# A change to a kernel

A Trainium2 kernel in raw Bass. Each change is traced through the code before it is run; then its result is given, and at the end why.

## The inputs

From the reference program:

~~~python
kernel_name = 'mk_lm_tower_d1_tok_ids512_r4_daef56'
~~~

The reference program's inputs, by name, type and shape:

~~~text
x: int32 [16, 256]
fside_BS_position: float32 [16, 256]
L0_tok_embeddings: float32 [3072, 128]
L0_tok_centers: float32 [3072]
L0_tok_log_variances: float32 [3072]
L0_attn_W_DQ: float32 [128, 64]
L0_attn_W_UQ: float32 [64, 256]
L0_attn_W_QR: float32 [64, 256]
L0_attn_W_DKV: float32 [128, 128]
L0_attn_W_UK: float32 [128, 64]
L0_attn_W_UV: float32 [128, 128]
L0_attn_W_KR: float32 [128, 64]
L0_attn_W_VR: float32 [128, 512]
L0_attn_W_O: float32 [512, 128]
L0_attn_q_ln_w: float32 [64]
L0_attn_kv_ln_w: float32 [128]
L0_attn_q_head_norm_w: float32 [64]
L0_attn_k_head_norm_w: float32 [64]
L0_ffn_w1: float32 [64, 128, 256]
L0_ffn_b1: float32 [64, 256]
L0_ffn_w2: float32 [64, 256, 128]
L0_ffn_b2: float32 [64, 128]
L0_ffn_router_w: float32 [128, 64]
L0_ffn_router_b: float32 [64]
~~~

## The kernel

This version passes the check below. Parts that the changes do not touch are left out, as marked.

~~~python
from contextlib import ExitStack
from dataclasses import dataclass
import numpy as np
import concourse.bass as bass
from concourse import mybir
F32 = mybir.dt.float32
F32R = mybir.dt.float32r
I32 = mybir.dt.int32
ACT = mybir.ActivationFunctionType
ALU = mybir.AluOpType
AX = mybir.AxisListType
P = 128
BATCH, SEQ, DIM = 16, 256, 128
TOKENS = BATCH * SEQ
TILES = TOKENS // P
# ... lines 16 to 27 left out
MASKED = -1.0e30
# ... lines 29 to 39 left out
BLOCKS = 24
HALVES = 2
SLOTS = 128
HALF_SLOTS = BLOCKS * SLOTS
HALF_TILES = TILES // HALVES
SLOT_TILES = HALVES * HALF_SLOTS // P
SPILL = HALVES * HALF_SLOTS
ROWS = SPILL + TOKENS
QUAD = 4
HRING = 3
LOADS_OF_HALF = HALF_SLOTS // P // QUAD
STORES_OF_HALF = LOADS_OF_HALF // HRING
# ... lines 52 to 54 left out
NH = HEADS + KV
LOW_AT, MIDDLE_AT, HIGH_AT = 34816, 53760, 135680
LATE_AT, TABLE_AT = 201984, 214272
def after(eng, sem, value):
    if not isinstance(value, int) or value > 0:
        eng.wait_ge(sem, value)
def hold(eng, sem, value):
    eng.wait_ge(sem, value)
    if not isinstance(value, int):
        eng.nop(nofuse=True)
def chain(eng, sem, done):
    count = [done]
    def mark(instruction):
        instruction.then_inc(sem, 1)
        count[0] = count[0] + 1
    def settle():
        hold(eng, sem, count[0])
    def link(instruction):
        mark(instruction)
        settle()
    return mark, settle, link
def chained(eng, sem, done):
    return chain(eng, sem, done)[2]
def repeat(eng, step, n, body=2):
# ... lines 79 to 85 left out
def lm_tower(nc, tok, pos, emb, centers, logvar, w_dq, w_uq, w_qr, w_dkv, w_uk, w_uv, w_kr, w_vr, w_o,
             q_ln, kv_ln, q_hn, k_hn, w1, b1, w2, b2, router_rev, router_b_rev, rope_cos, rope_sin, out):
    comb_rows = nc.dram_tensor("comb_rows", [EXPERTS, TOKENS], F32, kind="Internal").ap()
    by_slot = nc.dram_tensor("by_slot", [ROWS, P], F32, kind="Internal").ap()
    early_rows = nc.dram_tensor("early_rows", [HALF_SLOTS, DIM], F32, kind="Internal").ap()
    late_rows = nc.dram_tensor("late_rows", [HALF_SLOTS + TOKENS // HALVES, DIM], F32, kind="Internal").ap()
    mixed_rows = (early_rows, late_rows)
    with ExitStack() as whole:
        scattered = [whole.enter_context(nc.semaphore(f"scattered{k}")) for k in range(HALVES)]
        rows_back = [whole.enter_context(nc.semaphore(f"rows_back{q}")) for q in range(TILES // QUAD)]
        def keep(name, shape, dt=F32):
            return whole.enter_context(nc.sbuf_tensor(name, shape, dt))
        h = keep("h", [P, TILES, DIM])
        ident = keep("ident", [P, P])
# ... lines 100 to 102 left out
        ones = keep("ones", [P, P])
        with ExitStack() as attention:
            def part(name, shape, dt=F32):
                return attention.enter_context(nc.sbuf_tensor(name, shape, dt))
# ... lines 107 to 122 left out
            wsum = part("wsum", [P, TILES])
            rsum = part("rsum", [P, TILES])
            source = part("source", [P, TILES], I32)
            mixed = part("mixed", [P, HRING, QUAD, DIM])
            stored = [attention.enter_context(nc.semaphore(f"mixed_stored{k}")) for k in range(HRING)]
            w_loaded = attention.enter_context(nc.semaphore("w_loaded"))
            late_s = Place(nc, LATE_AT)("late_s", [P, SLOT_TILES // HALVES, P])
            late_in = [attention.enter_context(nc.semaphore(f"late_in{k}")) for k in range(LOADS_OF_HALF)]
            with ExitStack() as tower:
                flag = tower.enter_context(nc.sbuf_tensor("flag", [1, 1], I32))
                e = embed_buffers(nc, tower)
                npos = tower.enter_context(nc.sbuf_tensor("npos", [P, TILES], F32))
                def load_weights(sp):
                    return load_attention(sp, w, w_loaded, w_dq, w_uq, w_qr, w_dkv, w_uk, w_uv, w_kr, w_vr, w_o,
# ... lines 137 to 146 stand in the diff
                rms = mid.enter_context(nc.sbuf_tensor("rms", [P, TILES, NH], F32))
                qkn = mid.enter_context(nc.sbuf_tensor("qkn", [P, 2, NH, HD], F32))
                v_s = mid.enter_context(nc.sbuf_tensor("v_s", [P, 2, 2, KV * HD], F32))
                q_t = mid.enter_context(nc.sbuf_tensor("q_t", [P, 2, GROUP, P], F32))
                k_t = mid.enter_context(nc.sbuf_tensor("k_t", [P, 2, SEQ], F32))
                neg_max = mid.enter_context(nc.sbuf_tensor("neg_max", [P, 4, HEADS], F32))
                rowsum = mid.enter_context(nc.sbuf_tensor("rowsum", [P, 4, HEADS], F32))
                rinv = mid.enter_context(nc.sbuf_tensor("rinv", [P, 4, HEADS], F32))
                rms_ready = mid.enter_context(nc.semaphore("rms_ready"))
                res_added = mid.enter_context(nc.semaphore("res_added"))
                tile_copied = mid.enter_context(nc.semaphore("tile_copied"))
                low = Place(nc, LOW_AT)
                middle = Place(nc, MIDDLE_AT)
                high = Place(nc, HIGH_AT)
# ... lines 161 to 165 left out
                gelu_out = high("gelu_out", [P, 4, HIDDEN // P, GT])
                weighed = high("weighed", [P, 2, GT])
                y_sum = high("y_sum", [P, SWEEPS, GROUPS, GT])
                loader = ExpertLoads(f, comb_t, comb_rows, w1, b1, w2, b2)
# ... lines 170 to 177 stand in the diff
                route(block, router, qk_normed, y_ready, mv_copied, comb_t, comb_rows, f, loader)
                experts(nc, block, mid, middle, high, h, ident, x_hi, x_lo, f, loader, b_t, gelu_out, weighed, y_sum,
                        router, out)
def load_attention(sp, w, loaded, w_dq, w_uq, w_qr, w_dkv, w_uk, w_uv, w_kr, w_vr, w_o, q_ln, kv_ln, q_hn, k_hn,
                   rope_cos, rope_sin):
    def load(to, source):
        sp.dma_start(to, source).then_inc(loaded, 16)
# ... lines 185 to 212 left out
def embed_buffers(nc, ctx):
    def sb(name, shape):
        return ctx.enter_context(nc.sbuf_tensor(name, shape, F32))
# ... lines 216 to 220 left out
def slot_rows(half, i):
    first = half * HALF_SLOTS + i * QUAD * P
    return slice(first, first + QUAD * P)
def load_slots(sp, by_slot, half, gauss_s, slots_in):
    for i in range(LOADS_OF_HALF):
        sp.dma_start(gauss_s[:, i * QUAD:(i + 1) * QUAD, :],
                     by_slot[slot_rows(half, i), :].rearrange("(p s) d -> p s d", p=P)).then_inc(slots_in[i], 16)
def store_mixed(sp, mixed, rows, i, stored):
# ... lines 229 to 235 stand in the diff
        def sb(name, shape, dt=F32):
            return ctx.enter_context(nc.sbuf_tensor("b_" + name, shape, dt))
        def sem(name):
            handle = ctx.enter_context(nc.semaphore("b_" + name))
            numbers.append(handle.num)
            return handle
# ... lines 242 to 251 left out
        edge_diag = sb("edge_diag", [BLOCKS, 3, BLOCKS])
        zeros = sb("zeros", [P, P])
        earlier = sb("earlier", [P, P])
# ... lines 255 to 258 left out
        tokpos = sb("tokpos", [P, 3, TILES])
        own = sb("own", [P, BLOCKS, TILES])
# ... lines 261 to 273 left out
        top_a = sb("top_a", [P, QUAD, 8])
        top_b = sb("top_b", [P, TILES, 8])
# ... lines 276 to 281 stand in the diff
        gauss_s = sb("gauss_s", [P, SLOT_TILES // HALVES, P])
        gauss_t = sb("gauss_t", [P, 2, QUAD * P])
        ps_g = ctx.enter_context(nc.psum_tensor("b_ps_g", [P, 4, 512], F32))
        ps_a = ctx.enter_context(nc.psum_tensor("b_ps_a", [P, 512], F32))
        ps_b = ctx.enter_context(nc.psum_tensor("b_ps_b", [P, 512], F32))
        ps_turned = ctx.enter_context(nc.psum_tensor("b_ps_turned", [P, 512], F32))
# ... lines 288 to 301 left out
        edges_spread = sem("edges_spread")
# ... lines 303 to 306 left out
        counted = sem("counted")
# ... lines 308 to 315 left out
        slots_in = [sem(f"slots_in{k}") for k in range(LOADS_OF_HALF)]
        turned = sem("turned")
        copied = sem("copied")
# ... lines 319 to 324 stand in the diff
        def load_flag(eng, name):
            eng.wait_ge(flag_ready, 1)
# ... lines 327 to 333 stand in the diff
        def _(sp):
            sp.dma_start(tok_rows[:], tok.rearrange("b (t p) -> (b t) p", p=P)).then_inc(rows_in, 16)
            sp.dma_start(pos_rows[:], pos.rearrange("b (t p) -> (b t) p", p=P)).then_inc(rows_in, 16)
            sp.dma_start(tok_all[:], tok.rearrange("(a b) s -> a (b s)", a=1).broadcast_to([BLOCKS, TOKENS])
# ... lines 338 to 341 left out
            sp.dma_start(by_slot[0:SPILL, :].rearrange("(s p) d -> p s d", p=P),
                         zeros[:].unsqueeze(1).broadcast_to([P, SLOT_TILES, P])).then_inc(cleared, 16)
            sp.dma_start(table[:], emb.rearrange("(c p) d -> p c d", p=P)).then_inc(table_in, 16)
            load_weights(sp)
            for to, row in ((e["cent"], centers), (e["neg_prec"], logvar)):
                sp.dma_start(to[:], row.rearrange("(a n) -> a n", a=1).broadcast_to([P, CENTERS])
                             ).then_inc(wide_in, 16)
            sp.dma_start(mixed_rows[1][HALF_SLOTS:, :].rearrange("(t p) d -> p t d", p=P),
                         zeros[:].unsqueeze(1).broadcast_to([P, HALF_TILES, P])).then_inc(spare_cleared, 16)
            sp.wait_ge(scattered[0], 16 * HALF_TILES)
            load_slots(sp, by_slot, 0, gauss_s, slots_in)
# ... lines 353 to 360 stand in the diff
        def _(pool):
            pool.memset(ident[:], 0.0).then_inc(consts, 1)
            pool.memset(ones[:], 1.0).then_inc(consts, 1)
            pool.memset(zeros[:], 0.0).then_inc(consts, 1)
            pool.iota(block_col[:], pattern=[[0, 1]], base=0, channel_multiplier=1,
# ... lines 366 to 371 left out
            pool.affine_select(out=ident[:], in_=ident[:], compare_op=ALU.not_equal, fill=1.0, base=0,
                               pattern=[[-1, P]], channel_multiplier=1).then_inc(masks, 1)
            pool.affine_select(out=earlier[:], in_=ones[:], compare_op=ALU.is_gt, fill=0.0, base=0,
                               pattern=[[1, P]], channel_multiplier=-1).then_inc(masks, 1)
            pool.affine_select(out=goes_on[:].rearrange("p b (a t) -> p (b a) t", a=HALVES),
                               in_=ones[:, 0:1].unsqueeze(2).broadcast_to([P, BLOCKS * HALVES, HALF_TILES]),
                               compare_op=ALU.is_gt, fill=0.0, base=0,
                               pattern=[[0, BLOCKS * HALVES], [1, HALF_TILES]],
                               channel_multiplier=0).then_inc(masks, 1)
# ... lines 381 to 386 stand in the diff
                pool.wait_ge(chosen, t + 1)
                pool.indirect_dma_start(by_slot, bass.IndirectOffsetOnAxis(ap=dest[:, t:t + 1], axis=0),
                                        gauss[:, t, :], None).then_inc(scattered[t // HALF_TILES], 16)
            pool.drain()
            load_flag(pool, "pool")
        @block.scalar
        def _(act):
            act.wait_ge(blocks_in, 32)
            act.activation(block_exp[:], blocks[:, 1, :], ACT.Exp, scale=-1.0).then_inc(block_expd, 1)
            def squares(q):
                act.wait_ge(gathered, q + 1)
                if q >= 2:
                    act.wait_ge(z_ready, q - 1)
                for k in range(QUAD):
                    t = q * QUAD + k
                    last = act.activation(square[:, q % 2, k, :], of_tile(q, k)[:, 0:P], ACT.Square,
                                          bias=npos[:, t:t + 1])
                last.then_inc(squared, 1)
            def exponentials(q):
                act.wait_ge(z_ready, q + 1)
                act.activation(gauss[:, q * QUAD:(q + 1) * QUAD, :], z[:, q % 2], ACT.Exp).then_inc(gauss_ready, 1)
            def copy_turned(i):
                act.wait_ge(turned, i + 1)
                if i >= 2:
                    act.wait_ge(mixed_ready, i - 1)
                act.activation(gauss_t[:, i % 2], ps_turned[:], ACT.Copy).then_inc(copied, 1)
            def copy_mixed(i):
                act.wait_ge(mixed_ready, i + 1)
                if i >= HRING:
                    act.wait_ge(stored[i % HRING], 16 * (i // HRING))
                act.activation(mixed[:, i % HRING].rearrange("p s d -> p (s d)"), ps_mixed[:], ACT.Copy
# ... lines 418 to 430 stand in the diff
            load_flag(act, "act")
        @block.vector
        def _(dve):
            mark, settle, link = chain(dve, step_done, 0)
            def over_blocks(of_tiles):
                return of_tiles.unsqueeze(1).broadcast_to([P, BLOCKS, TILES])
            def over_tiles(of_blocks):
                return of_blocks.unsqueeze(2).broadcast_to([P, BLOCKS, TILES])
# ... lines 439 to 445 left out
            dve.scalar_tensor_tensor(out=abs_rows[:], in0=tok_f[:], scalar=CHR_JUMP, in1=pos_rows[:],
                                     op0=ALU.mult, op1=ALU.add).then_inc(abs_ready, 1)
# ... lines 448 to 450 left out
            dve.scalar_tensor_tensor(out=first_rows[:], in0=tok_f[:], scalar=float(SLOTS), in1=low_f[:],
                                     op0=ALU.mult, op1=ALU.add).then_inc(first_ready, 1)
# ... lines 453 to 457 left out
            dve.tensor_scalar(npos[:], ps_a[:, TILES:2 * TILES], -1.0, None, ALU.mult).then_inc(npos_ready, 1)
# ... lines 459 to 473 left out
            dve.tensor_reduce(counts[:], own[:].rearrange("p b (a t) -> p (b a) t", a=HALVES), AX.X, ALU.add
                              ).then_inc(counted, 1)
# ... lines 476 to 497 left out
            link(dve.tensor_tensor(slot[:], slot[:], spill[:], ALU.add))
            dve.tensor_copy(dest[:], slot[:])
            for k in range(HALVES):
                half = slice(k * HALF_TILES, (k + 1) * HALF_TILES)
                last = dve.tensor_scalar(source[:, half], slot[:, half], float(-k * HALF_SLOTS), float(HALF_SLOTS - 1),
# ... lines 503 to 508 stand in the diff
                    dve.wait_ge(gauss_ready, q - 1)
                for k in (0, 2):
# ... lines 511 to 524 left out
                for k in tiles:
                    t = q * QUAD + k
                    dve.scalar_tensor_tensor(out=gauss[:, t, :], in0=z[:, b, k, :],
# ... lines 528 to 543 stand in the diff
                                          op1=ALU.max))
            dve.tensor_reduce(doubts[:], doubt[:], AX.X, ALU.max).then_inc(doubts_ready, 1)
            dve.wait_ge(chosen, TILES)
            link(dve.reciprocal(rsum[:], wsum[:]))
# ... lines 548 to 551 left out
        def _(pe):
# ... lines 553 to 557 left out
            pe.transpose(ps_a[:, 2 * TILES:3 * TILES], first_rows[:], ident[0:TILES, 0:TILES]).then_inc(pos_turned, 1)
# ... lines 559 to 564 left out
                    last = pe.matmul(of_tile(q, k), is_block[:, t * P:(t + 1) * P],
                                     blocks[:].rearrange("b a j -> b (a j)"), start=True, stop=True)
                last.then_inc(gathered, 1)
# ... lines 568 to 574 stand in the diff
            for q in range(1, QUADS):
                gather(q)
            def turn(i):
# ... lines 578 to 582 left out
            def mix(i):
                pe.wait_ge(copied, i + 1)
                after(pe, mixed_copied, i)
                for s in range(QUAD):
                    last = pe.matmul(ps_mixed[:, s * DIM:(s + 1) * DIM], gauss_t[:, i % 2, s * P:(s + 1) * P],
# ... lines 588 to 593 stand in the diff
                    turn(i + 1)
                else:
                    pe.wait_ge(doubts_ready, 1)
                    pe.matmul(ps_a[0:1, 3 * TILES:3 * TILES + 1], doubts[:], ones[:, 0:1], start=True, stop=True
                              ).then_inc(flag_summed, 1)
                mix(i)
# ... lines 600 to 606 stand in the diff
    with ExitStack() as ctx:
        def sb(name, shape, dt=F32):
            return ctx.enter_context(nc.sbuf_tensor("g_" + name, shape, dt))
        def sem(name):
            return signals.enter_context(nc.semaphore("g_" + name))
# ... lines 612 to 616 left out
        wsum = sb("wsum", [P, RING])
        rsum = sb("rsum", [P, RING])
# ... lines 619 to 632 left out
        rows_out = sem("rows_out")
        def engine_program(eng, name, body):
            with eng.If(flag_of[name] > 0):
# ... lines 636 to 642 stand in the diff
                if in_range(t, TILES):
                    after(act, chosen, t - (RING - 1))
                    act.activation(z[:, r, :], cent[:], ACT.Square, bias=npos[:, bass.ds(t, 1)]).then_inc(squared, 1)
# ... lines 646 to 649 left out
            def copy_out(t, k):
                if in_range(t, TILES):
                    act.wait_ge(turned, t * PARTS + (k + 1))
                    after(act, product, (t - 1) * PARTS + (k + 1))
                    act.activation(gauss_t[:, k], ps_t[k][:], ACT.Copy).then_inc(copied, 1)
# ... lines 655 to 659 left out
            def body(act):
                act.activation(neg_prec[:], neg_prec[:], ACT.Exp, scale=-1.0).then_inc(prec_exp, 1)
                repeat(act, step, TILES, RING)
# ... lines 663 to 671 stand in the diff
            def step(t, r):
# ... lines 673 to 684 stand in the diff
            def select(t, r):
                link = chained(dve, sel_step, t * 5)
                hold(dve, gauss_ready, t + 1)
# ... lines 688 to 696 left out
            def step(t, r):
# ... lines 698 to 700 left out
                if in_range(done, TILES):
                    link = chained(dve, fin_step, done)
                    link(dve.reciprocal(rsum[:, ro:ro + 1], wsum[:, ro:ro + 1]))
                    dve.wait_ge(product, (done + 1) * PARTS)
                    dve.tensor_scalar(h[:, done, :], ps_h[:, ro % 2, 0:DIM], rsum[:, ro:ro + 1], None, ALU.mult
                                      ).then_inc(tile_done, 1)
# ... lines 707 to 712 stand in the diff
                dve.tensor_scalar(neg_prec[:], neg_prec[:], -0.5, None, ALU.mult).then_inc(prec, 1)
                repeat(dve, step, TILES, RING)
# ... lines 715 to 717 left out
        @block.tensor
        def _(pe):
# ... lines 720 to 739 left out
                    multiply(t - 1, (r - 1) % 2, k)
            def body(pe):
# ... lines 742 to 754 stand in the diff
    RES_COLS = C_COLS - C_KR
    KR_AT, RES_AT = slice(0, KV * DR), slice(KV * DR, RES_COLS)
    KV_COLS = KV * (DN + HD)
    SS_KV, SS_Q = 2 * P, 2 * P + QUAD
    with ExitStack() as ctx:
        def sb(name, shape, dt=F32):
            return ctx.enter_context(nc.sbuf_tensor("p_" + name, shape, dt))
        def sem(name):
            return signals.enter_context(nc.semaphore("p_" + name))
# ... lines 764 to 822 left out
        def both(n):
            first = tile_of(n)
# ... lines 825 to 827 left out
        def square(act, n):
            if in_range(n, TILES):
                act.wait_ge(roped, n + 2)
                after(act, head_sums, n - 2)
                act.activation(sq[:, n % 4:n % 4 + 2], qk[:, both(n)], ACT.Square).then_inc(squared, 2)
# ... lines 833 to 841 left out
        def head_means(dve, q):
            if in_range(q, QUADS):
                b = q % 2
                dve.wait_ge(head_sums, (q + 1) * QUAD)
                dve.scalar_tensor_tensor(out=hs[:, b, :, 0:HEADS], in0=hs[:, b, :, 0:HEADS], scalar=1.0 / HD,
                                         in1=eps_q[:, b].unsqueeze(2).broadcast_to([P, QUAD, HEADS]),
                                         op0=ALU.mult, op1=ALU.add)
                dve.tensor_scalar(hs[:, b, :, HEADS:NH], hs[:, b, :, HEADS:NH], 1.0 / HD, RMS_EPS, ALU.mult,
                                  ALU.add).then_inc(hs_ready, 1)
        def head_rms(dve, q):
            if in_range(q, QUADS):
                dve.wait_ge(h_rooted, q + 1)
# ... lines 854 to 873 stand in the diff
                if in_range(q, QUADS):
                    act.wait_ge(var_ready, q + 1)
                    act.activation(x_root[:, q % 2], var_eps[:, q % 2], ACT.Sqrt).then_inc(x_rooted, 1)
            def norm_x(q):
                if in_range(q, QUADS):
                    act.wait_ge(ln_ready, q + 1)
                    after(act, x_turned, q)
                    for k in range(QUAD):
                        last = act.activation(xn[:, k, :], h[:, q * QUAD + k, :], ACT.Identity,
                                              scale=rstd[:, q % 2, k:k + 1], bias=shift[:, q % 2, k:k + 1])
                    last.then_inc(x_normed, 1)
            def copy_x(q):
                if in_range(q, QUADS):
                    act.wait_ge(x_turned, q + 1)
                    act.activation(x_t[:, q % 2], ps_xkv[:], ACT.Copy).then_inc(x_copied, 1)
            def copy_c(q):
                if in_range(q, QUADS):
                    act.wait_ge(c_ready, q + 1)
                    after(act, ss_ready, q)
                    act.activation(ckv_sq[:], ps_xkv[:], ACT.Square)
                    act.activation(cq_sq[:], ps_cqs[:, 0:2 * P], ACT.Square)
                    act.activation(cq_t[:, q % 2], ps_cqs[:, 0:2 * P], ACT.Copy)
                    act.activation(ckv_t[:, q % 2], ps_xkv[:], ACT.Copy).then_inc(c_copied, 1)
            def root_kv(q):
                if in_range(q, QUADS):
                    act.wait_ge(kv_mean_ready, q + 1)
                    act.activation(kv_root[:], kv_mean[:], ACT.Sqrt).then_inc(kv_rooted, 1)
            def copy_tile(n):
                if in_range(n, TILES):
# ... lines 903 to 909 left out
                    act.wait_ge(res_added, n + 1)
                    act.activation(qk[:, t, HEADS:NH, 0:DN], k_nope, ACT.Copy, scale=rms_of)
                    act.activation(qk[:, t, HEADS:NH, DN:HD], k_rope, ACT.Copy)
                    act.activation(v_all[:, t, :], ps_rkv[:, b, RES_COLS:RES_COLS + KV_COLS][:, V_AT], ACT.Copy,
                                   scale=rms_of).then_inc(tile_copied, 1)
            def copy_late_turned(i):
                act.wait_ge(late_turned, i + 1)
                if i >= 2:
                    act.wait_ge(late_mixed, i - 1)
                act.activation(late_t[:, i % 2], ps_q[:, 1 + i % 2, :], ACT.Copy).then_inc(late_t_copied, 1)
            def copy_late_mixed(i):
                act.wait_ge(late_mixed, i + 1)
                act.wait_ge(stored[i % HRING], 16 * (STORES_OF_HALF + i // HRING))
                act.activation(mixed[:, i % HRING].rearrange("p s d -> p (s d)"), ps_rkv[:, 1 + i % 2, :], ACT.Copy
                               ).then_inc(late_copied, 1)
# ... lines 925 to 941 stand in the diff
                copy_c(s)
                root_heads(act, s - 2)
                copy_tile(first + 2)
                copy_tile(first + 3)
                root_x(s + 2)
                copy_x(s + 1)
# ... lines 948 to 952 left out
        def _(dve):
            mark, settle, link = chain(dve, dve_step, 0)
            def statistics(q):
                if in_range(q, QUADS):
                    b, at = q % 2, slice(q * QUAD, (q + 1) * QUAD)
                    dve.wait_ge(rows_back[q], 16 * QUAD)
# ... lines 959 to 985 left out
            def residual(n):
                if in_range(n, TILES):
                    t = tile_of(n)
                    dve.wait_ge(products, n + 1)
                    dve.scalar_tensor_tensor(out=h[:, t, :], in0=h[:, t, :], scalar=rsum[:, t:t + 1],
                                             in1=ps_rkv[:, n % SLOTS_OF, RES_AT], op0=ALU.mult, op1=ALU.add
                                             ).then_inc(res_added, 1)
            def rotate(n):
                if in_range(n, TILES):
# ... lines 995 to 999 left out
                    dve.wait_ge(tile_copied, n + 2)
# ... lines 1001 to 1005 left out
                    dve.tensor_tensor(pair[:, :, :, DN:HD], turned_cos[:], turned_sin[:], ALU.add).then_inc(roped, 2)
# ... lines 1007 to 1011 left out
            dve.wait_ge(w_loaded, 16 * LOADS_OF_ATTENTION)
# ... lines 1013 to 1028 left out
            for s in range(1, QUADS + 1):
                first = (s - 1) * QUAD
# ... lines 1031 to 1046 left out
        def _(pe):
            pe.wait_ge(w_loaded, 16 * LOADS_OF_ATTENTION)
# ... lines 1049 to 1052 left out
            def turn_late(i):
                pe.wait_ge(late_in[i], 16)
                after(pe, late_t_copied, i - 1)
                for s in range(QUAD):
                    last = pe.transpose(ps_q[:, 1 + i % 2, s * P:(s + 1) * P], late_s[:, i * QUAD + s, :], ident[:])
                last.then_inc(late_turned, 1)
            def mix_late(i):
                pe.wait_ge(late_t_copied, i + 1)
                after(pe, late_copied, i - 1)
                for s in range(QUAD):
# ... lines 1063 to 1068 stand in the diff
                                 stop=(j == GROUP - 1))
            last.then_inc(m_ready, 1)
            def turn_x(q):
                if in_range(q, QUADS):
                    pe.wait_ge(x_normed, q + 1)
                    after(pe, c_copied, q)
                    for k in range(QUAD):
                        last = pe.transpose(ps_xkv[:, k * P:(k + 1) * P], xn[:, k, :], ident[:])
                    last.then_inc(x_turned, 1)
            def latents(q):
                if in_range(q, QUADS):
                    pe.wait_ge(x_copied, q + 1)
                    after(pe, kv_mean_ready, q)
                    for g in range(2):
                        pe.matmul(ps_cqs[g * LQ:(g + 1) * LQ, 0:2 * P], w["latent"][:, C_Q:C_KV],
                                  x_t[:, q % 2, g * 2 * P:(g + 1) * 2 * P], start=True, stop=True)
                    pe.matmul(ps_xkv[:], w["latent"][:, C_KV:C_KR], x_t[:, q % 2], start=True, stop=True
                              ).then_inc(c_ready, 1)
            def sums(q):
                if in_range(q, QUADS):
                    pe.wait_ge(c_copied, q + 1)
                    for k in range(QUAD):
                        pe.matmul(ps_cqs[:, SS_KV + k:SS_KV + k + 1], ckv_sq[:, k * P:(k + 1) * P], ones[:, 0:1], start=True, stop=True)
                    for k in range(2):
                        last = pe.matmul(ps_cqs[:, SS_Q + k:SS_Q + k + 3:2], cq_sq[:, k * P:(k + 1) * P], halves[:],
                                         start=True, stop=True)
                    last.then_inc(ss_ready, 1)
            def pair(n):
                if in_range(n, TILES):
                    b = n // QUAD % 2
                    if n == 0:
                        pe.wait_ge(w_ready, 1)
                        pe.wait_ge(late_copied, LOADS_OF_HALF)
# ... lines 1102 to 1108 left out
                    for m in range(2):
                        k, slot = ORDER[(n + m) % QUAD], (n + m) % SLOTS_OF
                        at = slice(k * P, (k + 1) * P)
                        pe.matmul(ps_rkv[:, slot, 0:RES_COLS], x_t[:, b, at], w["latent"][:, W_RES], start=True,
# ... lines 1113 to 1126 stand in the diff
                pair(first + 2)
                sums(s)
                turn_x(s + 1)
        def last_head_sums(dve):
            sum_up(dve, TILES - 2)
            head_means(dve, QUADS - 1)
# ... lines 1133 to 1137 left out
def attend(nc, block, signals, h, ident, causal, w_out, k_scale, qk, v_all, rms, rms_ready, res_added, tile_copied, qkn, v_s, q_t,
# ... lines 1139 to 1142 left out
    with ExitStack() as ctx:
        def sb(name, shape, dt=F32):
            return ctx.enter_context(nc.sbuf_tensor(name, shape, dt))
        def sem(name):
            return signals.enter_context(nc.semaphore(name))
# ... lines 1148 to 1173 left out
        mixed = sem("mixed")
# ... lines 1175 to 1192 left out
        def _(act):
# ... lines 1194 to 1199 left out
            def copy_p(u, r, k):
                if in_range(u, UNITS):
                    act.wait_ge(p_turned, blocks_before(u, r) + k + 1)
                    act.activation(p_t[:, k], ps_p[:], ACT.Copy).then_inc(p_copied, 1)
# ... lines 1204 to 1519 left out
def routing(nc, signals, sb, lasting, ps_x, ps_l, ps_c, h, ident, ones_row, router_rev, router_b_rev, mv, rstd, x_hi,
            x_lo, comb_t, y_sum, f, b_t):
    QT = GT // P
    QUADS = TILES // QT
# ... lines 1524 to 1526 left out
    def sem(name):
        return signals.enter_context(nc.semaphore(name))
# ... lines 1529 to 1543 left out
    low = lasting("low", [P, QT, 8])
# ... lines 1545 to 1623 left out
    def copy_x(act, q):
        if in_range(q, QUADS):
            b = q % 2
            act.wait_ge(turned, q + 1)
            after(act, x_used, q - 1)
            act.activation(x_s[:, b], ps_x[b], ACT.Copy).then_inc(x_copied, 1)
            act.activation(x_hi[:, cols(q)], ps_x[b], ACT.Copy).then_inc(hi_ready, 1)
# ... lines 1631 to 1677 left out
    def choose_round(dve, q, n):
        taken, op = ROUNDS_OF_CHOICE[n]
        before = q * (2 * len(ROUNDS_OF_CHOICE) + 2)
        source = left if taken else neg_p(q)
# ... lines 1682 to 1697 left out
        before = q * (2 * rounds + 2)
# ... lines 1699 to 1713 left out
    def turn_x(pe, q):
        if in_range(q, QUADS):
            if q < ON_VECTOR:
                pe.wait_ge(normed, q + 1)
            else:
                pe.wait_ge(normed_late, q - ON_VECTOR + 1)
            after(pe, hi_ready, q - 1)
            for k in range(QT):
                last = pe.transpose(ps_x[q % 2][:, k * P:(k + 1) * P], xn[:, q % XN, k, :], ident[:])
            last.then_inc(turned, 1)
# ... lines 1724 to 1845 left out
def expert_buffers(nc, ctx, low, high):
    def sem(name):
        return ctx.enter_context(nc.semaphore(name))
# ... lines 1849 to 1859 left out
        "rows_out": sem("rows_out"),
# ... lines 1861 to 1894 left out
def experts(nc, block, signals, middle, high, h, ident, x_hi, x_lo, f, loader, b_t, gelu_out, weighed, y_sum, router,
            out):
    LAG = 4
    RING = LAG
# ... lines 1899 to 1907 left out
    with ExitStack() as ctx:
        def sem(name):
            return signals.enter_context(nc.semaphore(name))
# ... lines 1911 to 1926 left out
        stored = sem("stored")
# ... lines 1928 to 2045 left out
        def _(dve):
            def weigh(w, i, r):
                s, g, k = i * BODY + r, r % GROUPS, r // GROUPS
                S = w * STEPS + s
# ... lines 2050 to 2201 left out
~~~

## The check

Each version is built for the chip and then run in the instruction-level simulator with its race detector on. The run must end, and the outputs must be finite and agree with the reference within bounds. A version can fail by a data race, a semaphore race, a deadlock, NaN or inf, wrong values, a read of memory that it has not written, or a refusal by the build. The simulator fills memory that was never written with NaN and refuses most reads of bytes that still belong to an earlier tile. The race detector takes semaphore waits and drains, with what follows from them, as order. Queue order serves between TensorE's matmuls and transposes, except in the row-tile case below; on another engine it does not order a compute instruction's write after an earlier compute instruction's read, whatever the distance. It also counts as data races, when nothing orders them, two engines on one PSUM bank and 32-partition quadrant, reads included; two matmuls from different row tiles of one tiling mode into one bank and quadrant; and two Pool instructions in which different Q7 cores both read or both write the same 16 partitions, the cores being counted from each operand's start partition. A wait on an engine's compute instruction covers its earlier compute instructions. Most reads of SBUF or PSUM bytes last written under another tensor's name are refused, padding included.

## Change 1, to the kernel above

~~~diff
--- before.py
+++ after.py
@@ -137,10 +137,10 @@
                                           q_ln, kv_ln, q_hn, k_hn, rope_cos, rope_sin)
                 spent, flag_of = embed_by_block(nc, tok, pos, centers, logvar, emb, e, ident, ones, ones_row, causal,
                                                 npos, wsum, rsum, source, flag, by_slot, mixed, mixed_rows, stored,
-                                                scattered, late_s, late_in, load_weights)
+                                                scattered, load_weights)
                 block = attention.enter_context(nc.Block(name="tower"))
-                embed_general(nc, block, attention, e, h, ident, npos, wsum, rsum, source, mixed_rows, stored, flag_of,
-                              spent)
+                embed_general(nc, block, attention, e, h, ident, npos, wsum, rsum, source, mixed_rows, stored,
+                              rows_back, flag_of, spent)
             with ExitStack() as mid:
                 qk = mid.enter_context(nc.sbuf_tensor("qk", [P, TILES, NH, HD], F32))
                 v_all = mid.enter_context(nc.sbuf_tensor("v_all", [P, TILES, KV * HD], F32))
@@ -170,8 +170,8 @@
                 def make_router(ps_x, ps_l, ps_c):
                     return routing(nc, mid, Place(nc, middle.at), high, ps_x, ps_l, ps_c, h, ident, ones_row,
                                    router_rev, router_b_rev, mv, rstd, x_hi, x_lo, comb_t, y_sum, f, b_t)
-                last_heads = front(nc, block, mid, h, ident, ones, w, w_loaded, wsum, rsum, source, late_s, late_in,
-                                   e["table"], mixed, mixed_rows, stored, rows_back, qk, v_all, rms, rms_ready, res_added, tile_copied)
+                last_heads = front(nc, block, mid, h, ident, ones, w, w_loaded, wsum, rsum, source, by_slot, scattered,
+                                   late_s, late_in, e["table"], mixed, mixed_rows, stored, rows_back, qk, v_all, rms, rms_ready, res_added, tile_copied)
                 router, qk_normed, y_ready, mv_copied = attend(
                     nc, block, mid, h, ident, causal, w["out"], w["k_scale"], qk, v_all, rms, rms_ready, res_added,
                     tile_copied, qkn, v_s, q_t, k_t, neg_max, rowsum, rinv, mv, make_router, *last_heads)
@@ -229,7 +229,7 @@
     sp.dma_start(rows[slot_rows(0, i), :].rearrange("(p s) d -> p s d", p=P), mixed[:, i % HRING]
                  ).then_inc(stored[i % HRING], 16)
 def embed_by_block(nc, tok, pos, centers, logvar, emb, e, ident, ones, ones_row, causal, npos, wsum, rsum, source, flag,
-                   by_slot, mixed, mixed_rows, stored, scattered, late_s, late_in, load_weights):
+                   by_slot, mixed, mixed_rows, stored, scattered, load_weights):
     QUADS = TILES // QUAD
     table = e["table"]
     with ExitStack() as ctx:
@@ -276,6 +276,7 @@
         gauss = sb("gauss", [P, TILES, P])
         far = sb("far", [P, BLOCKS, TILES])
         beyond = sb("beyond", [P, BLOCKS, TILES])
+        edges_all = sb("edges_all", [P, 3 * BLOCKS])
         nearest = sb("nearest", [P, TILES])
         doubt = sb("doubt", [P, TILES])
         doubts = sb("doubts", [P, 1])
@@ -319,6 +320,9 @@
         mixed_ready = sem("mixed_ready")
         mixed_copied = sem("mixed_copied")
         doubts_ready = sem("doubts_ready")
+        edges_copied = sem("edges_copied")
+        far_step = sem("far_step")
+        far_ready = sem("far_ready")
         flag_summed = sem("flag_summed")
         flag_ready = sem("flag_ready")
         flag_of = {}
@@ -327,7 +331,6 @@
             flag_of[name] = eng.value_load(flag[0:1, 0:1], min_val=0, max_val=P)
         block = ctx.enter_context(nc.Block(name="by_block"))
         bases_at = slice(0, BLOCKS * HALVES)
-        edges_at = slice(bases_at.stop, bases_at.stop + 3 * BLOCKS)
         def of_tile(q, k):
             return ps_g[:, 2 * (q % 2) + k // 2, (k % 2) * 2 * P:(k % 2 + 1) * 2 * P]
         @block.sync
@@ -353,8 +356,6 @@
             for i in range(LOADS_OF_HALF):
                 sp.wait_ge(mixed_copied, i + 1)
                 store_mixed(sp, mixed, mixed_rows[0], i, stored)
-            sp.wait_ge(scattered[1], 16 * HALF_TILES)
-            load_slots(sp, by_slot, 1, late_s, late_in)
             sp.wait_ge(spare_cleared, 16)
             sp.wait_ge(wide_in, 32)
         @block.gpsimd
@@ -381,6 +382,22 @@
             pool.memset(ones_row[:], 1.0).then_inc(consts, 1)
             pool.affine_select(out=causal[:], in_=zeros[:], compare_op=ALU.is_ge, fill=MASKED, base=0,
                                pattern=[[-1, P]], channel_multiplier=1).then_inc(masks, 1)
+            mark, settle, link = chain(pool, far_step, 0)
+            low, high, weakest = (edges_all[:, k * BLOCKS:(k + 1) * BLOCKS].unsqueeze(2)
+                                  .broadcast_to([P, BLOCKS, TILES]) for k in range(3))
+            position = tokpos[:, 1, :].unsqueeze(1).broadcast_to([P, BLOCKS, TILES])
+            pool.wait_ge(edges_copied, 1)
+            pool.wait_ge(counted, 1)
+            mark(pool.tensor_tensor(far[:], low, position, ALU.subtract))
+            mark(pool.tensor_tensor(beyond[:], position, high, ALU.subtract))
+            settle()
+            mark(pool.tensor_scalar(far[:], far[:], 0.0, None, ALU.max))
+            link(pool.tensor_scalar(beyond[:], beyond[:], 0.0, None, ALU.max))
+            link(pool.tensor_tensor(far[:], far[:], beyond[:], ALU.add))
+            link(pool.tensor_tensor(far[:], far[:], far[:], ALU.mult))
+            mark(pool.tensor_tensor(far[:], far[:], weakest, ALU.mult))
+            link(pool.tensor_scalar(beyond[:], own[:], MASKED, None, ALU.mult))
+            pool.tensor_tensor(far[:], far[:], beyond[:], ALU.add).then_inc(far_ready, 1)
             pool.wait_ge(cleared, 16)
             pool.wait_ge(dest_ready, 1)
             for t in range(TILES):
@@ -418,13 +435,16 @@
                                ).then_inc(mixed_copied, 1)
             act.wait_ge(npos_ready, 1)
             squares(0)
-            for q in range(QUADS):
-                if q + 1 < QUADS:
-                    squares(q + 1)
-                else:
-                    copy_turned(0)
+            act.wait_ge(edges_spread, 1)
+            act.activation(edges_all[:], ps_turned[:, 0:3 * BLOCKS], ACT.Copy).then_inc(edges_copied, 1)
+            for q in range(QUADS - 1):
+                squares(q + 1)
                 exponentials(q)
-            for i in range(LOADS_OF_HALF):
+            copy_turned(0)
+            copy_turned(1)
+            copy_mixed(0)
+            exponentials(QUADS - 1)
+            for i in range(1, LOADS_OF_HALF):
                 if i + 1 < LOADS_OF_HALF:
                     copy_turned(i + 1)
                 copy_mixed(i)
@@ -503,6 +523,9 @@
                                          ALU.add, ALU.min)
             last.then_inc(dest_ready, 1)
             for q in range(QUADS):
+                if q == 1:
+                    dve.wait_ge(far_ready, 1)
+                    mark(dve.tensor_reduce(nearest[:], far[:].rearrange("p b t -> p t b"), AX.X, ALU.max))
                 b, tiles = q % 2, range(QUAD)
                 dve.wait_ge(squared, q + 1)
                 if q >= 2:
@@ -528,16 +551,6 @@
                                              scalar=top_b[:, t, TOPK - 9:TOPK - 8], in1=gauss[:, t, :],
                                              op0=ALU.is_ge, op1=ALU.mult, accum_out=wsum[:, t:t + 1]
                                              ).then_inc(chosen, 1)
-            dve.wait_ge(edges_spread, 1)
-            low, high, weakest = (over_tiles(ps_b[:, edges_at][:, k * BLOCKS:(k + 1) * BLOCKS]) for k in range(3))
-            position = over_blocks(tokpos[:, 1, :])
-            dve.tensor_tensor(far[:], low, position, ALU.subtract)
-            link(dve.tensor_tensor(beyond[:], position, high, ALU.subtract))
-            link(dve.tensor_tensor(far[:], far[:], beyond[:], ALU.max))
-            link(dve.scalar_tensor_tensor(out=far[:], in0=far[:], scalar=0.0, in1=far[:], op0=ALU.max, op1=ALU.mult))
-            link(dve.tensor_tensor(far[:], far[:], weakest, ALU.mult))
-            link(dve.scalar_tensor_tensor(out=far[:], in0=own[:], scalar=MASKED, in1=far[:], op0=ALU.mult, op1=ALU.add))
-            link(dve.tensor_reduce(nearest[:], far[:].rearrange("p b t -> p t b"), AX.X, ALU.max))
             link(dve.tensor_tensor(nearest[:], nearest[:], top_b[:, :, TOPK - 8], ALU.max))
             link(dve.tensor_tensor(doubt[:], nearest[:], top_b[:, :, TOPK - 9], ALU.is_ge))
             link(dve.scalar_tensor_tensor(out=doubt[:], in0=held[:], scalar=1.0, in1=doubt[:], op0=ALU.is_lt,
@@ -568,7 +581,7 @@
             pe.wait_ge(blocks_ready, 1)
             gather(0)
             pe.wait_ge(edges_ready, 1)
-            pe.matmul(ps_b[:, edges_at], ones[0:BLOCKS, :], edge_diag[:].rearrange("b a c -> b (a c)"), start=True,
+            pe.matmul(ps_turned[:, 0:3 * BLOCKS], ones[0:BLOCKS, :], edge_diag[:].rearrange("b a c -> b (a c)"), start=True,
                       stop=True).then_inc(edges_spread, 1)
             pe.wait_ge(counted, 1)
             pe.matmul(ps_b[:, bases_at], earlier[:], counts[:], start=True, stop=True).then_inc(based, 1)
@@ -588,6 +601,7 @@
                                      table[:, i * QUAD + s, :], start=True, stop=True)
                 last.then_inc(mixed_ready, 1)
             pe.wait_ge(table_in, 16)
+            pe.wait_ge(edges_copied, 1)
             turn(0)
             for i in range(LOADS_OF_HALF):
                 if i + 1 < LOADS_OF_HALF:
@@ -600,7 +614,11 @@
             load_flag(pe, "pe")
     assert numbers == list(range(numbers[0], numbers[-1] + 1))
     return range(numbers[0], numbers[-1] + 1), flag_of
-def embed_general(nc, block, signals, e, h, ident, npos, wsum_out, rsum_out, source, mixed_rows, stored, flag_of, spent):
+def gather_rows(pool, h, t, source, mixed_rows, rows_back):
+    pool.indirect_dma_start(h[:, t, :], None, mixed_rows[t // HALF_TILES],
+                            bass.IndirectOffsetOnAxis(ap=source[:, t:t + 1], axis=0)).then_inc(rows_back[t // QUAD], 16)
+def embed_general(nc, block, signals, e, h, ident, npos, wsum_out, rsum_out, source, mixed_rows, stored, rows_back, flag_of,
+                  spent):
     RING = 4
     PC = CHUNKS // PARTS
     cent, neg_prec, table = (e[k] for k in ("cent", "neg_prec", "table"))
@@ -636,7 +654,7 @@
                 for k in range(HRING):
                     eng.wait_ge(stored[k], 16 * STORES_OF_HALF)
                 body(eng)
-                eng.wait_ge(rows_out, 32)
+                eng.wait_ge(rows_out, 16)
         @block.scalar
         def _(act):
             def square(t, r):
@@ -663,9 +681,8 @@
                 for t in range(TILES, TILES + 3):
                     step(t, t % RING)
                 act.wait_ge(tile_done, TILES)
-                for k, first in ((0, 0), (1, HALF_SLOTS)):
-                    act.dma_start(mixed_rows[k][first:first + HALF_TILES * P, :].rearrange("(t p) d -> p t d", p=P),
-                                  h[:, k * HALF_TILES:(k + 1) * HALF_TILES, :]).then_inc(rows_out, 16)
+                act.dma_start(mixed_rows[1][HALF_SLOTS:, :].rearrange("(t p) d -> p t d", p=P),
+                              h[:, HALF_TILES:, :]).then_inc(rows_out, 16)
             engine_program(act, "act", body)
         @block.gpsimd
         def _(pool):
@@ -673,12 +690,14 @@
                 pool.wait_ge(squared, t + 1)
                 pool.tensor_tensor(z[:, r, :], z[:, r, :], neg_prec[:], ALU.mult).then_inc(z_ready, 1)
             def body(pool):
-                for k, first in ((0, 0), (1, HALF_SLOTS)):
-                    pool.iota(source[:, k * HALF_TILES:(k + 1) * HALF_TILES], pattern=[[P, HALF_TILES]], base=first,
-                              channel_multiplier=1)
+                pool.iota(source[:, HALF_TILES:], pattern=[[P, HALF_TILES]], base=HALF_SLOTS, channel_multiplier=1)
                 pool.wait_ge(prec, 1)
                 repeat(pool, step, TILES, RING)
             pool.sem_clear(spent)
+            for k in range(HRING):
+                pool.wait_ge(stored[k], 16 * STORES_OF_HALF)
+            for t in range(HALF_TILES):
+                gather_rows(pool, h, t, source, mixed_rows, rows_back)
             engine_program(pool, "pool", body)
         @block.vector
         def _(dve):
@@ -707,6 +726,8 @@
                 if not isinstance(t, int) or t >= 3:
                     hold(dve, tile_done, t - 2)
             def body(dve):
+                for q in range(HALF_TILES // QUAD):
+                    dve.wait_ge(rows_back[q], 16 * QUAD)
                 dve.memset(wsum_out[:], 1.0)
                 dve.memset(rsum_out[:], 1.0)
                 dve.wait_ge(prec_exp, 1)
@@ -742,13 +763,12 @@
                 repeat(pe, step, TILES, RING)
                 step(TILES, 0)
             engine_program(pe, "pe", body)
-def front(nc, block, signals, h, ident, ones, w, w_loaded, wsum, rsum, source, late_s, late_in, table, mixed,
-          mixed_rows, stored, rows_back, qk, v_all, rms, rms_ready, res_added, tile_copied):
+def front(nc, block, signals, h, ident, ones, w, w_loaded, wsum, rsum, source, by_slot, scattered, late_s, late_in,
+          table, mixed, mixed_rows, stored, rows_back, qk, v_all, rms, rms_ready, res_added, tile_copied):
     QUADS = TILES // QUAD
     ORDER = (0, 2, 1, 3)
     SLOTS_OF = 3
     AHEAD = 3
-    LATE_BEHIND = LOADS_OF_HALF - 2
     half = DR // 2
     K_NOPE, V_AT = slice(0, KV * DN), slice(KV * DN, KV * (DN + HD))
     W_RES = slice(C_KR, C_COLS)
@@ -854,20 +874,19 @@
                 dve.reciprocal(rms[:, q * QUAD:(q + 1) * QUAD, :], h_root[:]).then_inc(rms_ready, 1)
         @block.sync
         def _(sp):
+            sp.wait_ge(scattered[1], 16 * HALF_TILES)
+            load_slots(sp, by_slot, 1, late_s, late_in)
             for i in range(LOADS_OF_HALF):
                 sp.wait_ge(late_copied, i + 1)
                 store_mixed(sp, mixed, mixed_rows[1], i, stored)
         @block.gpsimd
         def _(pool):
-            for t in range(TILES):
-                if t % HALF_TILES == 0:
-                    for k in range(HRING):
-                        pool.wait_ge(stored[k], 16 * STORES_OF_HALF * (t // HALF_TILES + 1))
-                if t % QUAD == 0 and t // QUAD >= AHEAD:
+            for k in range(HRING):
+                pool.wait_ge(stored[k], 16 * STORES_OF_HALF * HALVES)
+            for t in range(HALF_TILES, TILES):
+                if t % QUAD == 0:
                     pool.wait_ge(kv_mean_ready, t // QUAD - AHEAD + 1)
-                pool.indirect_dma_start(h[:, t, :], None, mixed_rows[t // HALF_TILES],
-                                        bass.IndirectOffsetOnAxis(ap=source[:, t:t + 1], axis=0)
-                                        ).then_inc(rows_back[t // QUAD], 16)
+                gather_rows(pool, h, t, source, mixed_rows, rows_back)
         @block.scalar
         def _(act):
             def root_x(q):
@@ -925,17 +944,24 @@
             act.activation(warm[:], wsum[:, 0:1], ACT.Sqrt)
             copy_late_turned(0)
             for i in range(LOADS_OF_HALF):
-                if i == LATE_BEHIND:
+                if i + 1 < LOADS_OF_HALF:
+                    copy_late_turned(i + 1)
+                copy_late_mixed(i)
+                if i == 1:
                     root_x(0)
                     norm_x(0)
-                if i + 1 < LOADS_OF_HALF:
-                    copy_late_turned(i + 1)
-                if i == LOADS_OF_HALF - 1:
+                if i == 2:
                     copy_x(0)
-                copy_late_mixed(i)
-            root_x(1)
-            norm_x(1)
-            for s in range(QUADS + 1):
+                if i == 3:
+                    copy_c(0)
+                if i == 4:
+                    root_x(1)
+                    norm_x(1)
+            copy_x(1)
+            root_kv(0)
+            root_x(2)
+            norm_x(2)
+            for s in range(1, QUADS + 1):
                 first = (s - 1) * QUAD
                 copy_tile(first)
                 copy_tile(first + 1)
@@ -1063,6 +1089,7 @@
                     last = pe.matmul(ps_rkv[:, 1 + i % 2, s * DIM:(s + 1) * DIM], late_t[:, i % 2, s * P:(s + 1) * P],
                                      table[:, i * QUAD + s, :], start=True, stop=True)
                 last.then_inc(late_mixed, 1)
+            turn_late(0)
             pe.wait_ge(vr_copied, 1)
             for j in range(GROUP):
                 last = pe.matmul(ps_rkv[:, 0, 0:DIM], vr_t[:, j, :], w["out"][:, j, :], start=(j == 0),
@@ -1113,14 +1140,18 @@
                                   stop=True)
                         pe.matmul(ps_rkv[:, slot, RES_COLS:RES_COLS + KV_COLS], ckv_t[:, b, at], w["kv"][:],
                                   start=True, stop=True).then_inc(products, 1)
-            turn_late(0)
             for i in range(LOADS_OF_HALF):
                 if i + 1 < LOADS_OF_HALF:
                     turn_late(i + 1)
-                else:
+                mix_late(i)
+                if i == 2:
                     turn_x(0)
-                mix_late(i)
-            for s in range(QUADS + 1):
+                if i == 3:
+                    latents(0)
+                if i == 4:
+                    sums(0)
+            turn_x(1)
+            for s in range(1, QUADS + 1):
                 first = (s - 1) * QUAD
                 pair(first)
                 latents(s)
~~~

### Trace

1. The diff, in order.
- Call sites: `late_s`, `late_in` leave `embed_by_block`; `by_slot`, `scattered` enter `front`; `rows_back` enters `embed_general`.
- New SBUF `edges_all` [128, 72], 288 bytes; `edges_at` is dropped; new semaphores `edges_copied`, `far_step`, `far_ready`.
- SP of `by_block`: the `scattered[1]` wait and the second `load_slots` go.
- Pool: the `far`/`beyond` chain moves there from Vector.
- Scalar: edge copy out of `ps_turned`; two turned copies and `copy_mixed(0)` precede the last exponential.
- Vector: `nearest` reduces at q = 1; the old chain goes.
- PE: edge matmul into `ps_turned`, then a wait on `edges_copied`.
- General path: only the late half of rows; Pool gathers tiles 0..15 first; one `rows_out`.
- `front`: SP loads late slots, Pool gathers tiles 16..31, Scalar and PE interleave differently.

2. Constants. TILES = 32, HALF_TILES = 16, HALF_SLOTS = 3072, LOADS_OF_HALF = 6, STORES_OF_HALF = 2, QUADS = 8. Each `stored[k]` reaches 32 after the early half and 64 after the late one.

3. Is `edges_all` written before it is read, and is `ps_turned` free? PE writes columns 0..71 and increments `edges_spread`. Scalar waits for it, copies 72 columns and increments `edges_copied`. Pool waits for that. PE waits for `edges_copied` before `turn(0)`. PSUM goes through Scalar, so Pool never touches it. Closed.

4. The Pool chain. `counted` covers earlier Vector writes of `own` and of what fed it, `tokpos` included. Two marks make `far_step` 2, then a settle; the two maxima make 4; add 5; square 6; multiply 7; the mask into `beyond` 8, with a hold. The last add reads both after 8 and raises `far_ready`. The mask overwrites `beyond` after its reader was held at 5. All operands start at partition 0, so the same Q7 core serves each group. With low <= high, the sum of the two clipped distances equals the clipped maximum. Order and values hold.

5. `nearest` on Vector. The reduction at q = 1 follows `far_ready`. It is marked, and later settles in the selection use its count; the printed choosing instruction reads `top_b` as a scalar after selection, so it needs such a wait. The exact settles lie in omitted lines; nothing printed contradicts them.

6. Can the new Scalar order in `by_block` lock? `copy_turned(0)` needs `scattered[0]` at 256, which needs tiles 0..15, quads 0..3. Exponentials 0..6 are already issued. PE runs turn(0), turn(1), mix(0), which serves `copy_turned(1)` and `copy_mixed(0)`. Then exponential 7 runs. At i = 5 PE waits `doubts_ready`, which needs exponential 7, issued long before. No cycle. The Pool chain waits only on edges and counts, both ahead of the q loop.

7. Early gathers. Pool waits each `stored[k]` >= 32, all six early stores, then gathers tiles 0..15 into `h` and raises `rows_back[0..3]` to 64 each. The general Vector body waits for these before it can overwrite `h`. The Pool `iota` now writes columns 16..31 of `source`, away from the columns the early gathers read. Closed.

8. `front` interleaving. Trip i = 2: PE does turn_late(3), mix_late(2), turn_x(0); Scalar did norm_x(0) at i = 1, so `x_normed` is 1. At i = 3 `latents(0)` has `x_copied` 1, and Scalar's `copy_c(0)` follows. At i = 4 `sums(0)` has `c_copied` 1. Last trip: i = 5 mixes load 5 and turn_x(1) finds norm_x(1) issued. `root_kv(0)` now precedes `root_x(2)`; Vector's order there is left out. Late gather t = 16 waits `kv_mean_ready` >= 2, t = 28 waits 5; both come from quads already gathered early.

9. What went with the removed SP block? `sp.wait_ge(scattered[1], 16 * HALF_TILES)` was the only printed semaphore wait in `by_block` on the second-half scatters. Each one is `pool.indirect_dma_start(by_slot, ..., gauss[:, t, :], None)` for t = 16..31 and reads `b_gauss` asynchronously. `b_gauss` belongs to the `ctx` of `embed_by_block`, so its 32 * 128 * 4 = 16384 bytes per partition are released at the block's end and handed to later tensors.

10. Does something else hold the block's end for them? `pool.drain()` follows the scatters, but whether it waits for their DMA reads as well as for the engine is left open here. The Trainium skill's DMA page says that the completion semaphore is what tells that data has landed; issue from a queue does not. `doubts_ready` and the flag need `chosen` 32, which precedes the last scatters rather than following them. The remaining SP waits are `spare_cleared` and `wide_in`, for other transfers. The `stored` values come from the early half, fed by `scattered[0]` only. So, unless the drain covers them, t = 16..31 may be in flight when `tower` starts.

11. Which writes in `tower` are not behind a wait on `scattered[1]`? SP waits `scattered[1]`, so `late_s` and everything downstream of `late_in` is ordered. Not downstream: `act.activation(warm[:], wsum[:, 0:1], ACT.Sqrt)`, the Vector preparation after `w_loaded`, and the `vr_t` copy before `vr_copied`. Of these, `warm` and `vr_t` are `p_` tensors allocated over the region vacated by `e`, `npos` and the `b_` buffers. In the old code the SP wait and the block's end ordered all of them.

12. Does the address overlap? Both stacks begin above the same attention buffers. `b_gauss` follows embed buffers and several large block buffers; the `p_` tensors follow `qk`, `v_all` and others. The left-out shapes prevent an exact sum, but 16 KiB in the middle of the reused area is likely to meet an early-written tensor. The destination `by_slot` is safe, since its reads wait.

13. Weighing. The moved Pool chain, PSUM reuse, gathers and queue orders close as far as printed. Unless the drain covers them, the lost completion wait leaves DMA reads of freed `b_gauss` unordered against early `front` writes. The forecast is a data race there, tempered by the unseen layout.

Verdict before the run: it fails with a data race (chance of passing: 38 in 100).

### Result

The version passed the check. It also gave the right result on a Trainium2 chip.

## Why change 1 passed

A near version failed with a data race:

~~~text
PsumBankConflict: PSUM bank conflict (core 0): Activation READ(b_ps_b) and the earlier PE WRITE(b_ps_b) both use PSUM bank 5, partitions 0-31, and nothing orders them: the earlier instruction is PE instruction #9 and engine Activation is only synchronized with PE instructions through #8.
Prior Instruction I-703 :  PE Matmult wait:S[b_counted]>=1 out=[dt.float32@b_ps_b_set:[[512, 128], [1, 48]]] in=[dt.float32@b_counts_set:[[48, 128], [1, 48]], dt.float32@b_earlier_set:[[128, 128], [1, 128]]] start_tensor_calc=True stop_tensor_calc=True tile_size=(128, 128) tile_position=(0, 0)  update:S[b_based]++1
[cut]
~~~

From that version to this one:

~~~diff
--- before.py
+++ after.py
@@ -332,5 +332,4 @@
         block = ctx.enter_context(nc.Block(name="by_block"))
         bases_at = slice(0, BLOCKS * HALVES)
-        edges_at = slice(bases_at.stop, bases_at.stop + 3 * BLOCKS)
         def of_tile(q, k):
             return ps_g[:, 2 * (q % 2) + k // 2, (k % 2) * 2 * P:(k % 2 + 1) * 2 * P]
@@ -438,5 +437,5 @@
             squares(0)
             act.wait_ge(edges_spread, 1)
-            act.activation(edges_all[:], ps_b[:, edges_at], ACT.Copy).then_inc(edges_copied, 1)
+            act.activation(edges_all[:], ps_turned[:, 0:3 * BLOCKS], ACT.Copy).then_inc(edges_copied, 1)
             for q in range(QUADS - 1):
                 squares(q + 1)
@@ -583,5 +582,5 @@
             gather(0)
             pe.wait_ge(edges_ready, 1)
-            pe.matmul(ps_b[:, edges_at], ones[0:BLOCKS, :], edge_diag[:].rearrange("b a c -> b (a c)"), start=True,
+            pe.matmul(ps_turned[:, 0:3 * BLOCKS], ones[0:BLOCKS, :], edge_diag[:].rearrange("b a c -> b (a c)"), start=True,
                       stop=True).then_inc(edges_spread, 1)
             pe.wait_ge(counted, 1)
@@ -603,4 +602,5 @@
                 last.then_inc(mixed_ready, 1)
             pe.wait_ge(table_in, 16)
+            pe.wait_ge(edges_copied, 1)
             turn(0)
             for i in range(LOADS_OF_HALF):
~~~

The easiest place to break was the PSUM space read by the edge copy, now on Scalar. PE issues the edge matmul (`edges_spread`), then the bases matmul into `ps_b[:, bases_at]`, which waits only on `counted`.

In the near version the edges stood in `ps_b` at columns 48 to 119, beside the bases at 0 to 47. Scalar's copy waited on `edges_spread`, which covers PE only up to the edge matmul. The message says this: Activation is synchronized through PE #8, and the PE write of `b_ps_b`, I-703 (`update:S[b_based]++1`), is #9 in bank 5. Disjoint columns do not help. The check and the Trainium skill's PSUM page both count by bank and 32-partition quadrant, and there the skill describes a real hardware error.

Here both the matmul and the copy use `ps_turned`, a tensor of one full bank separate from `ps_b`, so the bases matmul no longer meets the copy. The next printed writer of `ps_turned` is `turn(0)`, and `pe.wait_ge(edges_copied, 1)` stands before it. The pass, in the simulator and in the chip run, agrees with this.

For the second risk, `b_gauss` after the moved `scattered[1]` wait, the pass shows only that the detector found no unordered access. Whether the layout or `pool.drain()` gives that is not shown.

The trace in hindsight. The forecast went wrong in steps 10 to 13. Step 12 says 16 KiB "is likely to meet an early-written tensor", with no addresses and no named tensor; a chance of overlap became the forecast. A race needs an unordered writer on those bytes. Step 11 listed early writers but placed none of them on `b_gauss`. Step 10 also gave no weight to `pool.drain()`, which follows every scatter, although the check's own text takes drains as order. Whether it covers the DMA reads was left unsettled, so the lost wait supported a question, not a verdict.

Step 3 closed the PSUM move correctly, but did not name the bases matmul, whose bank is why the separate tensor matters.

Step 8 is false in one clause: `kv_mean_ready` 5, awaited at t = 28, covers quads 0 to 4, and quad 4 is tiles 16 to 19, gathered late. There is still no cycle from that, since Pool issues those gathers before t = 28 and their own wait is for 2.

To carry over. When a PSUM read moves to another engine, list the producer's next writes to the same bank and quadrant, at any column, and find the wait that orders each. When a completion wait moves past a buffer's release, name a writer of those bytes before calling it a race.
